# Expert stage: expert-weight matmuls moved to split float32r operands, with the weight buffers laid out anew in SBUF

A Trainium2 kernel in raw Bass, reviewed for correctness before it was run.

## The reference

~~~python
import numpy as np
import jax
import jax.numpy as jnp
def _softmax(x, axis=-1):
    return jax.nn.softmax(x, axis=axis)
def _gelu(x):
    return jax.nn.gelu(x, approximate=True)
def _silu(x):
    return jax.nn.silu(x)
def _sigmoid(x):
    return jax.nn.sigmoid(x)
def _layernorm(x, axis=-1, eps=1e-05):
    m = jnp.mean(x, axis=axis, keepdims=True)
    v = jnp.var(x, axis=axis, keepdims=True)
    return (x - m) / jnp.sqrt(v + eps)
def _scatter_add(tgt, idx, src, axis=0):
    return tgt.at[idx].add(src)
def _segment_sum(src, seg, n):
    return jax.ops.segment_sum(src, seg, n)
kernel_name = 'mk_gnn_ffn_d1_gnn_r8_95a2b8'
def setup_inputs(seed: int=0):
    np.random.seed(seed)
    _w = jnp.asarray
    def _rec_inputs():
        import jax
        import jax.numpy as jnp
        _gk = jax.random.key(seed)
        x = -0.0002117 + 1 * jax.random.normal(jax.random.fold_in(_gk, 1), (12500, 256), jnp.float32)
        src = jax.random.randint(jax.random.fold_in(_gk, 2), (200000,), 0, 12500, jnp.int32)
        dst = jax.random.randint(jax.random.fold_in(_gk, 3), (200000,), 0, 12500, jnp.int32)
        _o = jnp.argsort(dst, stable=True)
        src = src[_o]
        dst = dst[_o]
        edge_weight = jax.random.uniform(jax.random.fold_in(_gk, 12), (200000,), jnp.float32, 0.0, 1)
        return (x, src, dst, edge_weight)
    x, src, dst, edge_weight = _rec_inputs()
    def _L0_gnn_setup():
        import jax, jax.numpy as jnp
        import numpy as np
        N = 12500
        E = 400000
        DI = 256
        DO = 256
        BN_EPS = 1e-05
        def _bn_relu(h, gamma, beta):
            mean = jnp.mean(h, axis=0)
            var = jnp.var(h, axis=0)
            hn = (h - mean) * jax.lax.rsqrt(var + BN_EPS)
            return jax.nn.relu(hn * gamma + beta)
        key = jax.random.key(seed)
        ks = jax.random.split(key, 6)
        x = jax.random.normal(ks[0], (N, DI), dtype=jnp.float32)
        edge_row = jax.random.randint(ks[1], (E,), 0, N, dtype=jnp.int32)
        edge_col = jax.random.randint(ks[2], (E,), 0, N, dtype=jnp.int32)
        edge_vals = jnp.ones((E,), dtype=jnp.float32)
        eps = jnp.zeros((1,), dtype=jnp.float32)
        W1 = jax.random.normal(ks[3], (DI, DO), dtype=jnp.float32) * 0.05
        b1 = jnp.zeros((DO,), dtype=jnp.float32)
        g1 = jnp.ones((DO,), dtype=jnp.float32)
        be1 = jnp.zeros((DO,), dtype=jnp.float32)
        W2 = jax.random.normal(ks[4], (DO, DO), dtype=jnp.float32) * 0.05
        b2 = jnp.zeros((DO,), dtype=jnp.float32)
        g2 = jnp.ones((DO,), dtype=jnp.float32)
        be2 = jnp.zeros((DO,), dtype=jnp.float32)
        return {'x': x, 'edge_row': edge_row, 'edge_col': edge_col, 'edge_vals': edge_vals, 'eps': eps, 'W1': W1, 'b1': b1, 'g1': g1, 'be1': be1, 'W2': W2, 'b2': b2, 'g2': g2, 'be2': be2}
    _L0_gnn_all = _L0_gnn_setup()
    _L0_gnn_in = {k: v for k, v in _L0_gnn_all.items() if k in ('eps', 'W1', 'b1', 'g1', 'be1', 'W2', 'b2', 'g2', 'be2')}
    del _L0_gnn_all
    def _L0_ffn_setup():
        import jax, jax.numpy as jnp
        import numpy as np
        C = 256
        HID = 1024
        E = 8
        TEMP = 1.0
        key = jax.random.key(seed)
        ks = jax.random.split(key, 7)
        x = jax.random.normal(ks[0], (8, 2048, C), dtype=jnp.float32)
        W1 = jax.random.normal(ks[1], (C, HID), dtype=jnp.float32) * 0.02
        b1 = jnp.zeros((HID,), dtype=jnp.float32)
        Wg = jax.random.normal(ks[2], (HID, E), dtype=jnp.float32) * 0.02
        bg = jnp.zeros((E,), dtype=jnp.float32)
        Wd = jax.random.normal(ks[3], (E, HID, C), dtype=jnp.float32) * 0.02
        bd = jnp.zeros((E, C), dtype=jnp.float32)
        return {'x': x, 'W1': W1, 'b1': b1, 'Wg': Wg, 'bg': bg, 'Wd': Wd, 'bd': bd}
    _L0_ffn_all = _L0_ffn_setup()
    _L0_ffn_in = {k: v for k, v in _L0_ffn_all.items() if k in ('W1', 'b1', 'Wg', 'bg', 'Wd', 'bd')}
    del _L0_ffn_all
    return {'x': x, 'src': src, 'dst': dst, 'edge_weight': edge_weight, 'L0_gnn_eps': _L0_gnn_in['eps'], 'L0_gnn_W1': _L0_gnn_in['W1'], 'L0_gnn_b1': _L0_gnn_in['b1'], 'L0_gnn_g1': _L0_gnn_in['g1'], 'L0_gnn_be1': _L0_gnn_in['be1'], 'L0_gnn_W2': _L0_gnn_in['W2'], 'L0_gnn_b2': _L0_gnn_in['b2'], 'L0_gnn_g2': _L0_gnn_in['g2'], 'L0_gnn_be2': _L0_gnn_in['be2'], 'L0_ffn_W1': _L0_ffn_in['W1'], 'L0_ffn_b1': _L0_ffn_in['b1'], 'L0_ffn_Wg': _L0_ffn_in['Wg'], 'L0_ffn_bg': _L0_ffn_in['bg'], 'L0_ffn_Wd': _L0_ffn_in['Wd'], 'L0_ffn_bd': _L0_ffn_in['bd']}
def reference(x, src, dst, edge_weight, L0_gnn_eps, L0_gnn_W1, L0_gnn_b1, L0_gnn_g1, L0_gnn_be1, L0_gnn_W2, L0_gnn_b2, L0_gnn_g2, L0_gnn_be2, L0_ffn_W1, L0_ffn_b1, L0_ffn_Wg, L0_ffn_bg, L0_ffn_Wd, L0_ffn_bd):
    import jax
    import jax.numpy as jnp
    def _L0_gnn_ref(x, edge_row, edge_col, edge_vals, eps, W1, b1, g1, be1, W2, b2, g2, be2):
        import jax, jax.numpy as jnp
        import numpy as np
        N = 12500
        E = 400000
        DI = 256
        DO = 256
        BN_EPS = 1e-05
        def _bn_relu(h, gamma, beta):
            mean = jnp.mean(h, axis=0)
            var = jnp.var(h, axis=0)
            hn = (h - mean) * jax.lax.rsqrt(var + BN_EPS)
            return jax.nn.relu(hn * gamma + beta)
        n = x.shape[0]
        msgs = edge_vals[:, None] * x[edge_col]
        agg = jax.ops.segment_sum(msgs, edge_row, num_segments=n)
        h = (1.0 + eps[0]) * x + agg
        h = _bn_relu(h @ W1 + b1, g1, be1)
        h = _bn_relu(h @ W2 + b2, g2, be2)
        return h
    def _L0_ffn_ref(x, W1, b1, Wg, bg, Wd, bd):
        import jax, jax.numpy as jnp
        import numpy as np
        C = 256
        HID = 1024
        E = 8
        TEMP = 1.0
        orig_shape = x.shape
        xf = x.reshape(-1, orig_shape[-1])
        H = jax.nn.gelu(xf @ W1 + b1, approximate=False)
        probs = jax.nn.softmax((H @ Wg + bg) / TEMP, axis=-1)
        assign = jnp.argmax(probs, axis=-1)
        out = jnp.zeros_like(xf)
        for e in range(Wd.shape[0]):
            y = H @ Wd[e] + bd[e]
            sel = (assign == e)[:, None]
            out = out + jnp.where(sel, probs[:, e:e + 1] * y, 0.0)
        return out.reshape(orig_shape)
    x = x + _L0_gnn_ref(_layernorm(x, axis=-1), src, dst, edge_weight, L0_gnn_eps, L0_gnn_W1, L0_gnn_b1, L0_gnn_g1, L0_gnn_be1, L0_gnn_W2, L0_gnn_b2, L0_gnn_g2, L0_gnn_be2)
    x = x + _L0_ffn_ref(_layernorm(x, axis=-1)[None], L0_ffn_W1, L0_ffn_b1, L0_ffn_Wg, L0_ffn_bg, L0_ffn_Wd, L0_ffn_bd)[0]
    return x
_drawn_inputs = setup_inputs
def setup_inputs(seed=0):
    import zlib
    import numpy as np
    out = dict(_drawn_inputs(seed))
    spreads = {'L0_gnn_b1': (0.0, 0.8),
     'L0_gnn_g1': (1.0, 0.2),
     'L0_gnn_be1': (0.0, 0.1),
     'L0_gnn_b2': (0.0, 0.8),
     'L0_gnn_g2': (1.0, 0.2),
     'L0_gnn_be2': (0.0, 0.1),
     'L0_ffn_b1': (0.0, 0.706),
     'L0_ffn_bg': (0.0, 0.489),
     'L0_ffn_bd': (0.0, 0.692)}
    factors = {'L0_ffn_W1': 3.259, 'L0_ffn_Wg': 3.452, 'L0_ffn_Wd': 3.99}
    for name, (base, spread) in spreads.items():
        noise = np.random.default_rng([zlib.crc32(name.encode()), seed]).standard_normal(out[name].shape)
        drawn = base * np.exp(spread * noise) if base else spread * noise
        out[name] = jnp.asarray(drawn.astype(out[name].dtype))
    for name, factor in factors.items():
        out[name] = (out[name] * factor).astype(out[name].dtype)
    return out
~~~

## The kernel before

This version passed the check below.

Parts that the change does not touch are left out, as marked.

~~~python
from contextlib import ExitStack
import concourse.bass as bass
from concourse import mybir
F32 = mybir.dt.float32
F32R = mybir.dt.float32r
BF16 = mybir.dt.bfloat16
I32 = mybir.dt.int32
ALU = mybir.AluOpType
ACT = mybir.ActivationFunctionType
AX = mybir.AxisListType
P = 128
N = 12500
E = 200000
D = 256
DH = D // P
HID = 1024
KC = HID // P
NE = 8
EPS = 1e-5
CH = 4
CN = CH * P
NCH = -(-N // CN)
NPAD = NCH * CN
LAST = NCH - 1
DUMMY = NPAD
ROWS = NPAD + P
STREAMS = 4
ZRUNS = 16
G = 8
GE = G * P
ETILES = -(-E // P)
EB = -(-ETILES // P)
ECOLS = EB * P
EGROUPS = ECOLS // G
PAIRS = -(-ETILES // (2 * G))
GROUPS = 2 * PAIRS
FULL_BLOCKS = E // (P * P)
REST = E - FULL_BLOCKS * P * P
REST_ROWS = REST // P
REST_LAST = REST % P
CAP = -(-(N + 2 * (P - 1)) // 8) * 8
PAIRS_E = NE // 2
NOWHERE = PAIRS_E * CAP
STRAY = NOWHERE + P
REGION_ROWS = STRAY + CN
PAY_X = HID
PAY_GATE = HID + D
PAY_TOKEN = PAY_GATE + NE
PAY = PAY_TOKEN + 4
NO_TOKEN = 1 << 20
TTILES = N // P + NE
RESIDUAL_AT = 0
TURN_LOGITS_AT = 1
CHOOSE_AT = 1
MOMENTS_AT = 2
COUNT_AT = 3
PLACE_AT = 3
NORMALISE_AT = 4
XN_AT = 5
def ds(start, size):
    return bass.ds(start, size)
class Steps:
# ... lines 63 to 71 left out
ROOT_GUESS = float(0x5F3759DF)
# ... lines 73 to 80 left out
class Memory:
    def __init__(self, nc, ctx, phase):
        self.nc, self.ctx, self.phase = nc, ctx, phase
    def sb(self, name, shape, dt=F32):
        return self.ctx.enter_context(self.nc.sbuf_tensor(f"{self.phase}_{name}", shape, dt))
    def ps(self, name, shape, dt=F32):
        return self.ctx.enter_context(self.nc.psum_tensor(f"{self.phase}_{name}", shape, dt))
    def sem(self, name):
        return self.ctx.enter_context(self.nc.semaphore(f"{self.phase}_{name}"))
def prepare(nc, c, x, src, dst, weight, gnn_eps, table, accs, halves, edge_cols, bases, flag):
    with ExitStack() as ctx:
# ... lines 92 to 147 left out
        with nc.Block() as block:
# ... lines 149 to 218 left out
            def _(dve):
# ... lines 220 to 246 left out
                def turn(i, s, before):
                    steps.restart()
                    dve.wait_ge(x_in[s], 16 * (before + 1) if not isinstance(i, int) or i < LAST else 16 * (before + 2))
                    for j in range(CH):
                        last = dve.bn_stats(stats[:, j, :], xt[:, s, j, :])
# ... lines 252 to 319 left out
def add_edges(nc, c, table, accs, halves, edge_cols, bases, flag):
    with ExitStack() as ctx:
# ... lines 322 to 354 left out
        QUADS = G // 2
        PER = G // STREAMS
# ... lines 357 to 364 left out
        with nc.Block() as block:
            @block.sync
            def _(sp):
                general = sp.value_load(flag[0:1, 0:1], min_val=0, max_val=1)
                def load_rows(i, s):
                    if later(i, 2):
                        sp.wait_ge(rows_done, i - 1)
                    sp.dma_start(rows[:, s, :], halves[:, ds(i * GE, GE)]).then_inc(rows_in[s], 16)
                def group(i, s, fast):
                    load_rows(i, s)
                    if fast:
# ... lines 376 to 378 left out
                        base = sp.value_load(bases[0:1, ds(i, 1)], min_val=0, max_val=N - 1)
                        sp.dma_start(window[:, s, :], table[ds(base, P), :]).then_inc(window_in[s], 16)
                with sp.If(general):
                    all_pairs(sp, lambda i, s: group(i, s, False))
# ... lines 383 to 423 left out
            def _(dve):
                general = dve.value_load(flag[0:1, 0:1], min_val=0, max_val=1)
                steps = Steps(dve, steps_sem)
                def group(i, s, fast):
                    steps.restart()
                    if later(i, 2):
                        dve.wait_ge(sums_done if not fast else mix_done, (QUADS if not fast else 1) * (i - 1))
                    steps.link(dve.tensor_copy(cols[:, s, :, :], edge_cols[:, ds(i, 1), :, :].rearrange("p o a t -> p (o a) t")))
                    target_f, local, wt, node_f = (cols[:, s, a, :] for a in range(4))
# ... lines 433 to 515 left out
            def _(act):
                general = act.value_load(flag[0:1, 0:1], min_val=0, max_val=1)
                def group_mix(i, s):
                    act.wait_ge(mix_done, i + 1)
                    if later(i, 2):
                        act.wait_ge(sums_done, QUADS * (i - 1))
                    act.activation(mix[:, s], ps_mix[:, :, :], ACT.Copy).then_inc(mix_ready, 1)
                def group_sums(i, s):
                    for q in range(QUADS):
                        act.wait_ge(sums_done, QUADS * i + q + 1)
                        if later(i, 2) and q == 0:
                            for k in range(STREAMS):
                                act.wait_ge(added[k], 16 * PER * (i - 1))
                        act.activation(sums[:, s, 2 * q:2 * q + 2, :], ps_sums[:, q, :, :], ACT.Copy).then_inc(sums_ready, 1)
                with act.If(general):
                    all_pairs(act, group_sums)
# ... lines 532 to 553 left out
def linear(nc, c, accs, w1, b1, g1, be1, w2, b2, g2, be2, hid, scale, shift):
    with ExitStack() as ctx:
# ... lines 556 to 593 left out
        with nc.Block() as block:
            @block.sync
            def _(sp):
                for a, (w, vs) in enumerate(((w1, (b1, g1, be1)), (w2, (b2, g2, be2)))):
                    sp.dma_start(w_sb[:, a, :, :], w.rearrange("(k p) o -> p k o", p=P)).then_inc(params_in, 16)
                    for b, v in enumerate(vs):
                        for h in range(DH):
                            sp.dma_start(vec[:, a, b, h:h + 1], v[h * P:(h + 1) * P].rearrange("(p o) -> p o", o=1)).then_inc(params_in, 16)
                def chunk(i, s, before):
# ... lines 603 to 605 left out
                    for k in range(STREAMS):
                        sp.dma_start(parts[:, s, k, :, :],
                                     accs[k][ds(i * CN, CN), :].rearrange("(j p) f -> p j f", p=P)).then_inc(parts_in[s], 16)
                all_chunks(sp, chunk)
            @block.vector
# ... lines 611 to 649 left out
            def _(pe):
                pe.wait_ge(params_in, 16 * 2 * (1 + 3 * DH))
                def turn(i, s):
                    pe.wait_ge(sum_ready, i + 1)
                    if second(i):
                        pe.wait_ge(hT_ready, i - 1)
                    for h in range(DH):
                        for j in range(CH):
                            ins = pe.transpose(ps_t[:, s, h, j * P:(j + 1) * P], parts[:, s, 0, j, h * P:(h + 1) * P], c.ident[:])
                    ins.then_inc(turned, 1)
                def layer(i, s, a, base):
                    pe.wait_ge(hT_ready, base + i + 1)
                    if base or second(i):
                        pe.wait_ge(hid_ready, DH * (base + i - 1))
# ... lines 664 to 684 left out
            def _(act):
                act.wait_ge(params_in, 16 * 2 * (1 + 3 * DH))
                def keep_turned(i, s):
                    act.wait_ge(turned, i + 1)
                    if second(i):
                        act.wait_ge(hid_done, DH * (i - 1))
                    act.activation(hT[:, s], ps_t[:, s], ACT.Copy).then_inc(hT_ready, 1)
                def keep_hidden(i, s, a, base):
                    for o in range(DH):
# ... lines 694 to 697 left out
                def norm(i, s):
                    act.wait_ge(hid_done, DH * (NCH + i - 1))
                    act.sem_inc(act_turn, 1)
                    for k in range(DH):
                        ins = act.activation(hT[:, s, k, :], columns(i, k), ACT.Relu,
                                             scale=sc1[:, k:k + 1], bias=sh1[:, k:k + 1])
                    ins.then_inc(hT_ready, 1)
                keep_turned(0, 0)
                keep_turned(1, 1)
# ... lines 707 to 727 left out
def gate(nc, c, x, w1, b1, wg, bg, wd, hid, expert_w, scale, shift, regions, ends):
    with ExitStack() as ctx:
# ... lines 730 to 808 left out
        PARAMS = 3 + KC
# ... lines 810 to 820 left out
        with nc.Block() as block:
            @block.sync
            def _(sp):
                def load(i):
                    if later(i):
                        sp.wait_ge(residual_ready, i)
                    sp.dma_start(xt[:, 0, :], x[ds(i * CN, P), :]).then_inc(x_in, 16)
                    if is_last(i):
                        part = N - LAST * CN - P
                        sp.dma_start(xt[0:part, 1, :], x[N - part:N, :]).then_inc(x_in, 16)
                    else:
                        sp.dma_start(xt[:, 1:CH, :], x[ds(i * CN + P, CN - P), :].rearrange("(j p) f -> p j f", p=P)).then_inc(x_in, 16)
                load(0)
                sp.dma_start(w_in_pay, w1.rearrange("(k p) o -> p k o", p=P)).then_inc(params_in, 16)
# ... lines 835 to 842 left out
                with sp.Fori(0, NE, 1) as e:
                    for u in range(2):
                        load(LAST - 2 * NE + 2 * e + u)
                    sp.wait_ge(out2_ready, 2 * e + 2)
                    sp.dma_start(expert_w[:, ds(e, 1), :, :].rearrange("p o k f -> p (o k) f"),
                                 wd.rearrange("e (k p) f -> p (e k) f", p=P)[:, ds(e * KC, KC), :]).then_inc(w_in, 16)
                load(LAST)
                sp.wait_ge(w_in, 16 * NE)
            @block.gpsimd
            def _(pool):
# ... lines 853 to 855 left out
                def send(i, s):
                    pool.wait_ge(where_ready, i + 1)
                    pool.wait_ge(x2_copied, i + 1)
                    pool.sem_inc(pool_turn, 1)
                    for j in range(CH):
                        pool.indirect_dma_start(
                            out=regions[:, :],
                            out_offset=bass.IndirectOffsetOnAxis(ap=where_i[:, s, j:j + 1], axis=0),
                            in_=pay[:, s, j, :], in_offset=None,
                        ).then_inc(sent[s], 16)
                def chunk(i, s, before):
# ... lines 867 to 870 left out
                    pool.wait_ge(residual_ready, i + 1)
                    pool.sem_inc(pool_turn, 1)
                    pool.tensor_copy(pay[:, s, :, PAY_X:PAY_X + D], x2[:, s]).then_inc(x2_copied, 1)
                all_chunks(pool, chunk)
# ... lines 875 to 878 left out
            def _(act):
                act.wait_ge(params_in, 16 * PARAMS)
                def second_output(i):
                    if later(i):
                        act.wait_ge(turned_back, i)
                        act.sem_inc(act_turn, 1)
                    for k in range(DH):
                        ins = act.activation(out2[:, k, :], hid[:, ds(i, 1), k, :].rearrange("p o n -> p (o n)"), ACT.Relu,
                                             scale=scale[:, k:k + 1], bias=shift[:, k:k + 1])
                    ins.then_inc(out2_ready, 1)
                def keep_xnT(i, s):
                    act.wait_ge(xn_turned, i + 1)
                    act.activation(xnT_hi[:, s], ps_x[:].rearrange("p c f -> p (c f)").rearrange("p (k n) -> p k n", k=DH),
                                   ACT.Copy).then_inc(xnT_hi_ready, 1)
                def keep_logits(i):
                    act.wait_ge(logit_sum, i + 1)
                    if later(i):
                        act.wait_ge(logit_done, i)
                        act.sem_inc(act_turn, 1)
                    act.activation(gT[:], ps_g[0:2 * NE, :], ACT.Copy).then_inc(logit_kept, 1)
                def chunk(i, s, before):
                    if not is_last(i):
                        second_output(i + 1)
                    for k in range(KC):
                        act.wait_ge(h_done, KC * i + k + 1)
                        act.sem_inc(act_turn, 1)
                        act.activation(act_h[:, k % 2, :], ps_h[:, k % 2, :], ACT.Gelu, bias=b_sb[:, k:k + 1])
                        act.activation(act_hi[:, k % 2, :], ps_h[:, k % 2, :], ACT.Gelu, bias=b_sb[:, k:k + 1]).then_inc(h_ready, 1)
                        if k == 0 and later(i):
                            keep_logits(i - 1)
                        if k == XN_AT and not is_last(i):
                            keep_xnT(i + 1, 1 - s)
                second_output(0)
# ... lines 912 to 915 left out
            def _(dve):
# ... lines 917 to 919 left out
                wg_hi, wg_lo = wg_parts[:, :, 0:NE], wg_parts[:, :, NE:2 * NE]
                steps.link(dve.tensor_copy(w_hi[:], w_in_pay))
                steps.link(dve.tensor_copy(wg_hi, wg_sb[:]))
                steps.link(dve.tensor_tensor(w_lo[:], w_in_pay, w_hi[:].bitcast(F32), ALU.subtract))
                steps.link(dve.tensor_tensor(wg_lo, wg_sb[:], wg_hi.bitcast(F32), ALU.subtract))
                dve.sem_inc(split, 1)
                dve.memset(pay[:, :, :, PAY_TOKEN:PAY], 0.0)
                dve.wait_ge(iotas, 3)
# ... lines 928 to 932 left out
                def residual(i, s):
# ... lines 934 to 937 left out
                    steps.link(dve.tensor_tensor(x2[:, s], xt[:], ps_x[:], ALU.add))
                    dve.sem_inc(residual_ready, 1)
                def moments(i, s):
                    for j in range(CH):
# ... lines 942 to 947 left out
                def normalise(i, s):
                    if later(i):
                        dve.wait_ge(xn_turned, i)
                    for j in range(CH):
                        ins = dve.tensor_scalar(xn[:, j, :], x2[:, s, j, :], mv[:, j, 0:1],
                                                rstd[:, j, 0:1], ALU.subtract, ALU.mult)
                    ins.then_inc(xn_ready, 1)
                def keep_xnT_rest(i, s):
                    dve.wait_ge(xnT_hi_ready, i + 1)
                    dve.sem_inc(dve_turn, 1)
                    dve.tensor_tensor(xnT_lo[:, s], ps_x[:].rearrange("p c f -> p (c f)").rearrange("p (k n) -> p k n", k=DH),
                                      xnT_hi[:, s].bitcast(F32), ALU.subtract).then_inc(xnT_ready, 1)
                def keep_rest(i, k):
                    dve.wait_ge(h_ready, KC * i + k + 1)
                    dve.sem_inc(dve_turn, 1)
                    dve.tensor_tensor(act_lo[:, k % 2, :], act_h[:, k % 2, :], act_hi[:, k % 2, :].bitcast(F32),
                                      ALU.subtract).then_inc(act_lo_ready, 1)
                def keep_back(i, s, k, before):
                    if k == 0 and later(i, 2):
                        dve.wait_ge(sent[s], 16 * CH * before)
                    dve.wait_ge(back_done, KC * i + k + 1)
                    dve.tensor_copy(pay[:, s, :, k * P:(k + 1) * P], ps_b[:, k % 2, :, :]).then_inc(back_ready, 1)
                def choose(i, s):
# ... lines 971 to 973 left out
                    steps.link(dve.tensor_reduce(best[:], logit[:], AX.X, ALU.max))
                    steps.link(dve.tensor_tensor(gates, logit[:], best[:].unsqueeze(2).to_broadcast(wide), ALU.subtract))
                    dve.tensor_copy(pay[:, s, :, PAY_TOKEN], token[:])
                    steps.link(dve.scalar_tensor_tensor(key[:], gates, 0.0, c.rev[:].unsqueeze(1).to_broadcast(wide),
# ... lines 978 to 985 left out
                def find_places(i, s):
# ... lines 987 to 997 left out
                    steps.link(dve.tensor_tensor(first[:], first[:], ps_place[:, CH, :], ALU.add))
                    dve.sem_inc(where_ready, 1)
                def chunk(i, s, before):
                    steps.restart()
                    for k in range(KC):
                        if k > 0:
                            keep_back(i, s, k - 1, before)
                        elif later(i):
                            keep_back(i - 1, 1 - s, KC - 1, None)
                        keep_rest(i, k)
                        if not is_last(i):
                            if k == RESIDUAL_AT:
                                residual(i + 1, 1 - s)
# ... lines 1011 to 1031 left out
                steps.link(dve.tensor_scalar(sign[:], sign[:], 0.5 * (P - 1), -0.5 * (P - 1), ALU.mult, ALU.add))
                steps.link(dve.tensor_tensor(ends[:], first[:], sign[:], ALU.add))
            @block.tensor
            def _(pe):
# ... lines 1036 to 1051 left out
                def back(i, k):
                    pe.wait_ge(h_ready, KC * i + k + 1)
                    if k >= 2 or later(i):
                        pe.wait_ge(back_ready, KC * i + k - 1)
                    for j in range(CH):
                        ins = pe.transpose(ps_b[:, k % 2, j, :], act_h[:, k % 2, j * P:(j + 1) * P], c.ident[:])
                    ins.then_inc(back_done, 1)
                def add_logits(i, k):
                    if k == 0 and later(i):
                        pe.wait_ge(logit_kept, i)
                    pe.wait_ge(act_lo_ready, KC * i + k + 1)
                    pe.sem_inc(pe_turn, 1)
                    pe.matmul(ps_g[0:2 * NE, :], wg_parts[:, k, :], act_hi[:, k % 2, :], start=(k == 0), stop=False)
                    ins = pe.matmul(ps_g[0:2 * NE, :], wg_parts[:, k, :], act_lo[:, k % 2, :], start=False, stop=(k == KC - 1))
                    if k == KC - 1:
                        ins.then_inc(logit_sum, 1)
                def turn_logits(i):
                    pe.wait_ge(logit_kept, i + 1)
                    if later(i):
                        pe.wait_ge(chosen_ready, i)
                        pe.wait_ge(where_ready, i)
                    pe.sem_inc(pe_turn, 1)
                    for j in range(CH):
                        ins = pe.matmul(ps_gate[:, j, :], gT[:, j * P:(j + 1) * P], fold[:], start=True, stop=True)
                    ins.then_inc(logit_done, 1)
                def count(i):
# ... lines 1078 to 1080 left out
                    for j in range(CH + 1):
                        for b in range(min(j, CH)):
                            ins = pe.matmul(ps_place[:, j, :], c.ones16[:], chosen16[:, b, :],
                                            start=(b == 0), stop=(j == CH and b == CH - 1))
                        if j < CH:
                            ins = pe.matmul(ps_place[:, j, :], c.after[:], chosen16[:, j, :], start=(j == 0), stop=True)
                    ins.then_inc(place_done, 1)
                def chunk(i, s, before):
                    for k in range(KC):
                        if k == 0:
                            pe.wait_ge(xnT_ready, i + 1)
                        if k >= 2 or later(i):
                            pe.wait_ge(h_ready, KC * i + k - 1)
                        for q in range(DH):
                            for w, a in ((w_hi, xnT_hi), (w_hi, xnT_lo), (w_lo, xnT_hi)):
                                ins = pe.matmul(ps_h[:, k % 2, :], w[:, q, k * P:(k + 1) * P], a[:, s, q, :],
                                                start=(q == 0 and w is w_hi and a is xnT_hi),
                                                stop=(q == DH - 1 and w is w_lo))
                        ins.then_inc(h_done, 1)
                        if k > 0:
                            back(i, k - 1)
                        elif later(i):
                            back(i - 1, KC - 1)
                        if k == TURN_LOGITS_AT and later(i):
                            turn_logits(i - 1)
                        if k == COUNT_AT and later(i):
                            count(i - 1)
                        if k == XN_AT and not is_last(i):
                            turn_xn(i + 1)
                        if k > 0:
                            add_logits(i, k - 1)
                        elif later(i):
                            add_logits(i - 1, KC - 1)
                        if k == 0 and not is_last(i):
                            turn_back(i + 1)
                turn_back(0)
                turn_xn(0)
                all_chunks(pe, chunk)
                back(LAST, KC - 1)
                add_logits(LAST, KC - 1)
                turn_logits(LAST)
                count(LAST)
def experts(nc, c, w_sb, bd, regions, ends, out):
    SLOTS = 6
    with ExitStack() as ctx:
        m = Memory(nc, ctx, "exp")
        b_sb = m.sb("b_sb", [P, NE, D])
        none = m.sb("none", [P, PAY])
        tile_i = m.sb("tile_i", [P, TTILES], I32)
        tile_f = m.sb("tile_f", [P, TTILES])
        past = m.sb("past", [P, TTILES])
        row = m.sb("row", [P, TTILES])
        expert = m.sb("expert", [P, TTILES])
        row_i = m.sb("row_i", [P, TTILES], I32)
        expert_i = m.sb("expert_i", [P, TTILES], I32)
        first = m.sb("first", [P, NE], I32)
        ntiles = m.sb("ntiles", [P, NE], I32)
        ntiles_f = m.sb("ntiles_f", [P, NE])
        cum = m.sb("cum", [P, NE])
        sign_i = m.sb("sign_i", [P, NE], I32)
        sign = m.sb("sign", [P, NE])
        offset = m.sb("offset", [P, NE])
        expd = m.sb("expd", [P, 2, NE])
        total = m.sb("total", [P, 2, 1])
        prob = m.sb("prob", [P, 2, 1])
        pay = m.sb("pay", [P, SLOTS, PAY])
        hT = m.sb("hT", [P, 2, KC, P])
        res = m.sb("res", [P, 2, D])
        token = m.sb("token", [P, 2, 1], I32)
        ps_t = m.ps("ps_t", [P, 2, KC, P])
        ps_y = m.ps("ps_y", [P, 2, 512])
        w_in = m.sem("w_in")
        iotas = m.sem("iotas")
        none_set = m.sem("none_set")
        none_out = m.sem("none_out")
        table_ready = m.sem("table_ready")
        pay_in = [m.sem(f"pay_in{s}") for s in range(SLOTS)]
        turned = m.sem("turned")
        hT_ready = m.sem("hT_ready")
        total_ready = m.sem("total_ready")
        y_done = m.sem("y_done")
        res_ready = m.sem("res_ready")
        out_done = [m.sem(f"out_done{s}") for s in range(2)]
        pool_turn = m.sem("pool_turn")
        dve_turn = m.sem("dve_turn")
        sp_turn = m.sem("sp_turn")
        steps_sem = m.sem("steps")
        U = SLOTS
        FULL = TTILES // U
        def all_tiles(eng, tile):
            for u in range(U):
                tile(u, u, 0)
            with eng.Fori(1, FULL, 1) as i:
                for u in range(U):
                    tile(U * i + u, u, i)
            for u in range(TTILES - U * FULL):
                tile(U * FULL + u, u, FULL)
        def later(i, by):
            return not isinstance(i, int) or i >= by
        with nc.Block() as block:
            @block.sync
            def _(sp):
                sp.wait_ge(none_set, 1)
                for e in range(NE):
                    end = sp.value_load(ends[0:1, e:e + 1], min_val=0, max_val=NOWHERE - P)
                    sp.dma_start(regions[ds(end, P), :], none[:]).then_inc(none_out, 16)
                sp.dma_start(regions[NOWHERE:NOWHERE + P, :], none[:]).then_inc(none_out, 16)
                sp.dma_start(b_sb[:].rearrange("p e f -> p (e f)"), bd.rearrange("e f -> (e f)").partition_broadcast(P)).then_inc(w_in, 16)
                sp.wait_ge(none_out, 16 * (NE + 1))
                sp.wait_ge(table_ready, 1)
                def tile(i, u, turn):
                    if later(i, SLOTS):
                        sp.wait_ge(res_ready, i - SLOTS + 1)
                        sp.sem_inc(sp_turn, 1)
                    at = sp.value_load(row_i[0:1, ds(i, 1)], min_val=0, max_val=NOWHERE)
                    sp.dma_start(pay[:, u % SLOTS, :], regions[ds(at, P), :]).then_inc(pay_in[u % SLOTS], 16)
                all_tiles(sp, tile)
            @block.gpsimd
            def _(pool):
                pool.iota(tile_i[:], [[1, TTILES]], base=0, channel_multiplier=0).then_inc(iotas, 1)
                pool.iota(first[:], [[CAP, PAIRS_E], [CAP - P, 2]], base=0, channel_multiplier=0).then_inc(iotas, 1)
                pool.iota(sign_i[:], [[0, PAIRS_E], [-2, 2]], base=1, channel_multiplier=0).then_inc(iotas, 1)
                def tile(i, u, turn):
                    pool.wait_ge(res_ready, i + 1)
                    pool.sem_inc(pool_turn, 1)
                    pool.indirect_dma_start(
                        out=out[:, :], out_offset=bass.IndirectOffsetOnAxis(ap=token[:, u % 2, :], axis=0),
                        in_=res[:, u % 2, :], in_offset=None, bounds_check=N - 1, oob_is_err=False,
                    ).then_inc(out_done[u % 2], 16)
                all_tiles(pool, tile)
                pool.wait_ge(out_done[0], 16 * ((TTILES + 1) // 2))
                pool.wait_ge(out_done[1], 16 * (TTILES // 2))
            @block.scalar
            def _(act):
                def tile(i, u, turn):
                    s = u % 2
                    act.wait_ge(turned, i + 1)
                    if later(i, 2):
                        act.wait_ge(y_done, i - 1)
                    act.activation(hT[:, s], ps_t[:, s], ACT.Copy).then_inc(hT_ready, 1)
                    if later(i, 2):
                        act.wait_ge(res_ready, i - 1)
                    act.activation(expd[:, s, :], pay[:, u % SLOTS, PAY_GATE:PAY_GATE + NE], ACT.Exp,
                                   accum_out=total[:, s, :]).then_inc(total_ready, 1)
                all_tiles(act, tile)
            @block.vector
            def _(dve):
                steps = Steps(dve, steps_sem)
                steps.link(dve.memset(none[:], 0.0))
                dve.memset(none[:, PAY_TOKEN:PAY_TOKEN + 1], float(NO_TOKEN)).then_inc(none_set, 1)
                dve.wait_ge(iotas, 3)
                steps.link(dve.tensor_copy(sign[:], sign_i[:]))
                steps.link(dve.tensor_copy(tile_f[:], tile_i[:]))
                steps.link(dve.tensor_tensor(cum[:], ends[:], first[:], ALU.subtract))
                steps.link(dve.tensor_tensor(cum[:], cum[:], sign[:], ALU.mult))
                steps.link(dve.tensor_scalar(cum[:], cum[:], float(P - 1), None, ALU.add))
                steps.link(dve.tensor_copy(ntiles[:], cum[:]))
                steps.link(dve.tensor_scalar(ntiles[:], ntiles[:], 7, None, ALU.arith_shift_right))
                steps.link(dve.tensor_copy(ntiles_f[:], ntiles[:]))
                steps.link(dve.tensor_copy(cum[:], ntiles_f[:]))
                for e in range(1, NE):
                    steps.link(dve.tensor_tensor(cum[:, e:e + 1], cum[:, e:e + 1], cum[:, e - 1:e], ALU.add))
                steps.link(dve.tensor_tensor(offset[:], ntiles_f[:], cum[:], ALU.subtract))
                steps.link(dve.tensor_tensor(offset[:], offset[:], sign[:], ALU.mult))
                steps.link(dve.scalar_tensor_tensor(offset[:], offset[:], float(P), first[:], ALU.mult, ALU.add))
                steps.link(dve.memset(expert[:], 0.0))
                for e in range(NE):
                    steps.link(dve.scalar_tensor_tensor(expert[:], tile_f[:], cum[:, e:e + 1], expert[:], ALU.is_ge, ALU.add))
                steps.link(dve.tensor_scalar(row[:], expert[:], float(NE), float(NOWHERE), ALU.is_equal, ALU.mult))
                for e in range(NE):
                    way = float(P) if e % 2 == 0 else float(-P)
                    steps.link(dve.tensor_scalar(past[:], tile_f[:], way, offset[:, e:e + 1], ALU.mult, ALU.add))
                    steps.link(dve.scalar_tensor_tensor(past[:], expert[:], float(e), past[:], ALU.is_equal, ALU.mult))
                    steps.link(dve.tensor_tensor(row[:], row[:], past[:], ALU.add))
                steps.link(dve.tensor_copy(row_i[:], row[:]))
                steps.link(dve.tensor_scalar(expert_i[:], expert[:], float(NE - 1), None, ALU.min))
                dve.sem_inc(table_ready, 1)
                dve.wait_ge(w_in, 16)
                dve.sem_inc(dve_turn, 1)
                def tile(i, u, turn):
                    s = u % 2
                    steps.restart()
                    e = dve.value_load(expert_i[0:1, ds(i, 1)], min_val=0, max_val=NE - 1)
                    dve.wait_ge(y_done, i + 1)
                    if later(i, 2):
                        dve.wait_ge(out_done[s], 16 * (3 * turn + u // 2))
                    dve.sem_inc(dve_turn, 1)
                    steps.link(dve.tensor_tensor(res[:, s, :], ps_y[:, s, 0:D], b_sb[:, ds(e, 1), :].rearrange("p o f -> p (o f)"), ALU.add))
                    dve.tensor_copy(token[:, s, :], pay[:, u % SLOTS, PAY_TOKEN:PAY_TOKEN + 1])
                    dve.wait_ge(total_ready, i + 1)
                    dve.sem_inc(dve_turn, 1)
                    steps.link(dve.reciprocal(prob[:, s, :], total[:, s, :]))
                    dve.scalar_tensor_tensor(res[:, s, :], res[:, s, :], prob[:, s, :],
                                             pay[:, u % SLOTS, PAY_X:PAY_X + D], ALU.mult, ALU.add).then_inc(res_ready, 1)
                all_tiles(dve, tile)
            @block.tensor
            def _(pe):
                pe.wait_ge(table_ready, 1)
                def turn_tile(i, u, turn):
                    s = u % 2
                    pe.wait_ge(pay_in[u % SLOTS], 16 * (turn + 1))
                    if later(i, 2):
                        pe.wait_ge(hT_ready, i - 1)
                    for k in range(KC):
                        ins = pe.transpose(ps_t[:, s, k, :], pay[:, u % SLOTS, k * P:(k + 1) * P], c.ident[:])
                    ins.then_inc(turned, 1)
                def multiply(i, s):
                    e = pe.value_load(expert_i[0:1, ds(i, 1)], min_val=0, max_val=NE - 1)
                    pe.wait_ge(hT_ready, i + 1)
                    if later(i, 2):
                        pe.wait_ge(res_ready, i - 1)
                    for k in range(KC):
                        ins = pe.matmul(ps_y[:, s, 0:D], hT[:, s, k, :], w_sb[:, ds(e, 1), k, :].rearrange("p o f -> p (o f)"),
                                        start=(k == 0), stop=(k == KC - 1))
                    ins.then_inc(y_done, 1)
                turn_tile(0, 0, 0)
                for u in range(1, U):
                    turn_tile(u, u, 0)
                    multiply(u - 1, (u - 1) % 2)
                with pe.Fori(1, FULL, 1) as i:
                    for u in range(U):
                        turn_tile(U * i + u, u, i)
                        multiply(U * i + u - 1, (u - 1) % 2)
                for u in range(TTILES - U * FULL):
                    turn_tile(U * FULL + u, u, FULL)
                    multiply(U * FULL + u - 1, (u - 1) % 2)
                multiply(TTILES - 1, (TTILES - 1) % 2)
def gnn_ffn(nc, x, src, dst, edge_weight, gnn_eps, gnn_w1, gnn_b1, gnn_g1, gnn_be1, gnn_w2, gnn_b2, gnn_g2, gnn_be2,
            ffn_w1, ffn_b1, ffn_wg, ffn_bg, ffn_wd, ffn_bd, out):
    table = nc.dram_tensor("node_table", [ROWS, D], F32).ap()
    accs = [nc.dram_tensor(f"accumulator{k}", [ROWS, D], F32).ap() for k in range(STREAMS)]
    halves = nc.dram_tensor("target_halves", [2, ECOLS * P], BF16).ap()
    regions = nc.dram_tensor("regions", [REGION_ROWS, PAY], F32).ap()
    with ExitStack() as whole:
        m = Memory(nc, whole, "all")
        c = Constants(m)
        ends = m.sb("ends", [P, NE], I32)
        scale = m.sb("scale", [P, DH])
        shift = m.sb("shift", [P, DH])
        with ExitStack() as ctx:
            e = Memory(nc, ctx, "edges")
            edge_cols = e.sb("cols", [P, EGROUPS, 4, G])
            bases = e.sb("bases", [1, EGROUPS], I32)
            flag = e.sb("flag", [P, 1], I32)
            c.for_edges(e)
            prepare(nc, c, x, src, dst, edge_weight, gnn_eps, table, accs, halves, edge_cols, bases, flag)
            add_edges(nc, c, table, accs, halves, edge_cols, bases, flag)
        with ExitStack() as ctx:
            nodes = Memory(nc, ctx, "nodes").sb("hid", [P, NCH, DH, CN])
            hid = nodes[:]
            expert_w = hid.rearrange("p c h n -> p (c h n)")[:, 0:NE * KC * D].rearrange("p (e k f) -> p e k f", e=NE, k=KC)
            linear(nc, c, accs, gnn_w1, gnn_b1, gnn_g1, gnn_be1, gnn_w2, gnn_b2, gnn_g2, gnn_be2, hid, scale, shift)
            gate(nc, c, x, ffn_w1, ffn_b1, ffn_wg, ffn_bg, ffn_wd, hid, expert_w, scale, shift, regions, ends)
            experts(nc, c, expert_w, ffn_bd, regions, ends, out)
_INS = ['x', 'src', 'dst', 'edge_weight', 'L0_gnn_eps', 'L0_gnn_W1', 'L0_gnn_b1', 'L0_gnn_g1', 'L0_gnn_be1',
        'L0_gnn_W2', 'L0_gnn_b2', 'L0_gnn_g2', 'L0_gnn_be2', 'L0_ffn_W1', 'L0_ffn_b1', 'L0_ffn_Wg', 'L0_ffn_bg',
        'L0_ffn_Wd', 'L0_ffn_bd']
def kernel(**inputs):
    import numpy as _np
    import concourse.bacc as _bacc
    from concourse.bass_utils import run_bass_kernel_spmd as _run
    nc = _bacc.Bacc("TRN2", target_bir_lowering=False, num_devices=1)
    arrays, args = {}, []
    for name in _INS:
        a = _np.ascontiguousarray(inputs[name])
        arrays[f"in_{name}_dram"] = a
        args.append(nc.dram_tensor(f"in_{name}_dram", a.shape, mybir.dt.from_np(a.dtype), kind="ExternalInput").ap())
    args.append(nc.dram_tensor("out_0_dram", [N, D], F32, kind="ExternalOutput").ap())
    gnn_ffn(nc, *args)
    return _run(nc, [arrays], core_ids=[0]).results[0]["out_0_dram"]
~~~

## The change

The change replaces the float32 matmuls of the expert stage by three float32r products per K-tile: high by high, high by low and low by high. This keeps nearly full precision at the faster matmul rate. The scalar engine rounds the weights and the turned activations to their high parts, and the vector engine subtracts to get the low parts. To fit SBUF, the buffer that holds the node activations is released first, and `w_lo` is laid over the float32 weights that it is computed from.

~~~diff
--- before.py
+++ after.py
@@ -1123,9 +1123,11 @@
 def experts(nc, c, w_sb, bd, regions, ends, out):
     SLOTS = 6
     with ExitStack() as ctx:
         m = Memory(nc, ctx, "exp")
+        w_lo = m.sb("w_lo", [P, NE, KC, D], F32R)
         b_sb = m.sb("b_sb", [P, NE, D])
+        w_hi = m.sb("w_hi", [P, NE, KC, D], F32R)
         none = m.sb("none", [P, PAY])
         tile_i = m.sb("tile_i", [P, TTILES], I32)
         tile_f = m.sb("tile_f", [P, TTILES])
         past = m.sb("past", [P, TTILES])
@@ -1143,9 +1145,10 @@
         expd = m.sb("expd", [P, 2, NE])
         total = m.sb("total", [P, 2, 1])
         prob = m.sb("prob", [P, 2, 1])
         pay = m.sb("pay", [P, SLOTS, PAY])
-        hT = m.sb("hT", [P, 2, KC, P])
+        hT_hi = m.sb("hT_hi", [P, 2, KC, P], F32R)
+        hT_lo = m.sb("hT_lo", [P, 2, KC, P], F32R)
         res = m.sb("res", [P, 2, D])
         token = m.sb("token", [P, 2, 1], I32)
         ps_t = m.ps("ps_t", [P, 2, KC, P])
         ps_y = m.ps("ps_y", [P, 2, 512])
@@ -1155,8 +1158,11 @@
         none_out = m.sem("none_out")
         table_ready = m.sem("table_ready")
         pay_in = [m.sem(f"pay_in{s}") for s in range(SLOTS)]
         turned = m.sem("turned")
+        w_hi_ready = m.sem("w_hi_ready")
+        w_split = m.sem("w_split")
+        hT_hi_ready = m.sem("hT_hi_ready")
         hT_ready = m.sem("hT_ready")
         total_ready = m.sem("total_ready")
         y_done = m.sem("y_done")
         res_ready = m.sem("res_ready")
@@ -1211,14 +1217,16 @@
                 pool.wait_ge(out_done[0], 16 * ((TTILES + 1) // 2))
                 pool.wait_ge(out_done[1], 16 * (TTILES // 2))
             @block.scalar
             def _(act):
+                for e in range(NE):
+                    act.activation(w_hi[:, e], w_sb[:, e], ACT.Copy).then_inc(w_hi_ready, 1)
                 def tile(i, u, turn):
                     s = u % 2
                     act.wait_ge(turned, i + 1)
                     if later(i, 2):
                         act.wait_ge(y_done, i - 1)
-                    act.activation(hT[:, s], ps_t[:, s], ACT.Copy).then_inc(hT_ready, 1)
+                    act.activation(hT_hi[:, s], ps_t[:, s], ACT.Copy).then_inc(hT_hi_ready, 1)
                     if later(i, 2):
                         act.wait_ge(res_ready, i - 1)
                     act.activation(expd[:, s, :], pay[:, u % SLOTS, PAY_GATE:PAY_GATE + NE], ACT.Exp,
                                    accum_out=total[:, s, :]).then_inc(total_ready, 1)
@@ -1254,13 +1262,24 @@
                     steps.link(dve.tensor_tensor(row[:], row[:], past[:], ALU.add))
                 steps.link(dve.tensor_copy(row_i[:], row[:]))
                 steps.link(dve.tensor_scalar(expert_i[:], expert[:], float(NE - 1), None, ALU.min))
                 dve.sem_inc(table_ready, 1)
+                for e in range(NE):
+                    dve.wait_ge(w_hi_ready, e + 1)
+                    dve.tensor_tensor(w_lo[:, e], w_sb[:, e], w_hi[:, e].bitcast(F32), ALU.subtract).then_inc(w_split, 1)
                 dve.wait_ge(w_in, 16)
                 dve.sem_inc(dve_turn, 1)
+                def keep_rest(i, s):
+                    dve.wait_ge(hT_hi_ready, i + 1)
+                    if later(i, 2):
+                        dve.wait_ge(y_done, i - 1)
+                    dve.sem_inc(dve_turn, 1)
+                    dve.tensor_tensor(hT_lo[:, s], ps_t[:, s], hT_hi[:, s].bitcast(F32), ALU.subtract).then_inc(hT_ready, 1)
                 def tile(i, u, turn):
                     s = u % 2
                     steps.restart()
+                    if not isinstance(i, int) or i + 1 < TTILES:
+                        keep_rest(i + 1, 1 - s)
                     e = dve.value_load(expert_i[0:1, ds(i, 1)], min_val=0, max_val=NE - 1)
                     dve.wait_ge(y_done, i + 1)
                     if later(i, 2):
                         dve.wait_ge(out_done[s], 16 * (3 * turn + u // 2))
@@ -1271,12 +1290,14 @@
                     dve.sem_inc(dve_turn, 1)
                     steps.link(dve.reciprocal(prob[:, s, :], total[:, s, :]))
                     dve.scalar_tensor_tensor(res[:, s, :], res[:, s, :], prob[:, s, :],
                                              pay[:, u % SLOTS, PAY_X:PAY_X + D], ALU.mult, ALU.add).then_inc(res_ready, 1)
+                keep_rest(0, 0)
                 all_tiles(dve, tile)
             @block.tensor
             def _(pe):
                 pe.wait_ge(table_ready, 1)
+                pe.wait_ge(w_split, NE)
                 def turn_tile(i, u, turn):
                     s = u % 2
                     pe.wait_ge(pay_in[u % SLOTS], 16 * (turn + 1))
                     if later(i, 2):
@@ -1289,10 +1310,11 @@
                     pe.wait_ge(hT_ready, i + 1)
                     if later(i, 2):
                         pe.wait_ge(res_ready, i - 1)
                     for k in range(KC):
-                        ins = pe.matmul(ps_y[:, s, 0:D], hT[:, s, k, :], w_sb[:, ds(e, 1), k, :].rearrange("p o f -> p (o f)"),
-                                        start=(k == 0), stop=(k == KC - 1))
+                        for h, w in ((hT_hi, w_hi), (hT_hi, w_lo), (hT_lo, w_hi)):
+                            ins = pe.matmul(ps_y[:, s, 0:D], h[:, s, k, :], w[:, ds(e, 1), k, :].rearrange("p o f -> p (o f)"),
+                                            start=(k == 0 and h is hT_hi and w is w_hi), stop=(k == KC - 1 and h is hT_lo))
                     ins.then_inc(y_done, 1)
                 turn_tile(0, 0, 0)
                 for u in range(1, U):
                     turn_tile(u, u, 0)
@@ -1330,9 +1352,11 @@
             hid = nodes[:]
             expert_w = hid.rearrange("p c h n -> p (c h n)")[:, 0:NE * KC * D].rearrange("p (e k f) -> p e k f", e=NE, k=KC)
             linear(nc, c, accs, gnn_w1, gnn_b1, gnn_g1, gnn_be1, gnn_w2, gnn_b2, gnn_g2, gnn_be2, hid, scale, shift)
             gate(nc, c, x, ffn_w1, ffn_b1, ffn_wg, ffn_bg, ffn_wd, hid, expert_w, scale, shift, regions, ends)
-            experts(nc, c, expert_w, ffn_bd, regions, ends, out)
+        with ExitStack() as ctx:
+            expert_w = Memory(nc, ctx, "nodes").sb("expert_w", [P, NE, KC, D])[:]
+        experts(nc, c, expert_w, ffn_bd, regions, ends, out)
 _INS = ['x', 'src', 'dst', 'edge_weight', 'L0_gnn_eps', 'L0_gnn_W1', 'L0_gnn_b1', 'L0_gnn_g1', 'L0_gnn_be1',
         'L0_gnn_W2', 'L0_gnn_b2', 'L0_gnn_g2', 'L0_gnn_be2', 'L0_ffn_W1', 'L0_ffn_b1', 'L0_ffn_Wg', 'L0_ffn_bg',
         'L0_ffn_Wd', 'L0_ffn_bd']
 def kernel(**inputs):
~~~

## The check

The check is the build for the chip, then a run in the instruction-level simulator with its race detector on. The run must end, and the outputs must be finite and agree with the reference within bounds. The ways it can end:

A. it passes
B. a data race: two accesses to the same memory (SBUF, PSUM or DRAM) that nothing orders, a PSUM bank conflict among them
C. a semaphore race: a wait that different increments can meet, or an increment or clear that is not ordered with a wait and can change what the wait sees
D. deadlock or hang: instructions wait on each other for ever, whether the build finds the cycle, the simulator stops, or the run times out
E. NaN or inf turns up in an output or on the way
F. wrong values: finite, but they differ from the reference by more than the check allows
G. a read of memory that was never written or still holds another tile's data, or an access out of bounds
H. the build refuses the kernel: no space, an operand or instruction that the hardware rules do not allow, or a check of the builder such as low-precision accumulation
I. the chip stops the program with an error

## The review, before the run

**Overlay of the weights.** This place deserves the least trust. The gate stage loads the weights through a view of `nodes_hid`. They are then read through a new tensor, `Memory(nc, ctx, "nodes").sb("expert_w", ...)`, which nothing writes and whose context closes before `experts` runs.
- The overlay relies on three allocations starting at one address: `hid` (102400 B), `expert_w` (65536 B) and `w_lo` (65536 B, the first allocation in `experts`). A stack allocator gives that.
- The order e, k, f matches the old view, so the bytes are the same.
- `b_sb` follows at 64 KiB and `w_hi` at 72 KiB, so neither touches the live weights.
- The open question is whether the builder or simulator objects to reading these bytes through another, already released tensor. No line shown closes it.

**Splitting the weights.** The scalar engine writes `w_hi[:, e]` and increments `w_hi_ready`. The vector engine waits for `e + 1` and only then overwrites `w_sb[:, e]` through `w_lo[:, e]`, an exact elementwise in-place subtract. The tensor engine waits `pe.wait_ge(w_split, NE)`, which is 8 increments against 8. The first scalar read relies on `sp.wait_ge(w_in, 16 * NE)` in the gate stage and on ordering at the end of a block. Earlier phases rely on that too: `linear` starts loading over old buffers at once.

**`hT_hi` and `hT_lo`.** Slot s is reused two tiles later.
- The scalar engine waits `y_done >= i - 1`, so the multiply of tile i-2 is done. That multiply waited on `hT_ready`, so the vector read of the old `hT_hi` is done too.
- `keep_rest` waits on the same `y_done` count before it writes `hT_lo`.
- For `hT_hi` and `hT_lo` the multiply waits only on `hT_ready`, now raised by the vector engine, and gets `hT_hi` transitively. The gate's chunk reads `xnT_hi` after `xnT_ready` in the same way.

**`ps_t` and `ps_y`.** Each `ps_t` slot is 4 KiB, two banks; each `ps_y` slot is one bank. The scalar engine reads a slot, then the vector engine reads it after `hT_hi_ready`, then the tensor engine rewrites it after `hT_ready >= i - 1`. The two readers never overlap on a bank, and the next tile uses the other two banks.

**Counts.** TTILES is 97 + 8 = 105, with U = 6, FULL = 17 and a tail of 3. `keep_rest` runs once before the loop and in tiles 0 to 103, which is 105 times. Loop index 101 calls `keep_rest(102)`, and the guard stops the last call. The slots stay aligned because U is even.

**Deadlock.** Vector tile i first needs `hT_hi` of tile i+1. That needs `turned` at i+2 and `y_done` at i. The tensor order is turn(i), multiply(i-1), turn(i+1), multiply(i), so neither needs vector tile i. The scalar engine's previous `exp` needs `res_ready >= i - 1`, vector tile i-2. Payload tile i+1 needs only `res_ready >= i - 4`. There is no cycle.

**Space.** The stage takes 139264 B for the two weight parts and the bias, 5168 for `none`, 31008 for `pay`, 16384 for the two activation parts, 2048 for `res` and about 3.5 KB of small tables: about 197400 B. The Trainium skill's page "SBUF — State Buffer" gives about 208 KiB usable, 212992 B. About 15 KB is left for the constants, whose sizes are not shown.

**Operands and numerics.** Both matmul operands are F32R and were written as F32R. The subtract takes one PSUM input. `start` is set only on the first of 24 products and `stop` only on the last. Dropping low by low is harmless, and the gate already uses this split. The dynamic expert index was already used on the moving operand.

**Remaining doubt on races.** `keep_rest` has the `dve_turn` increment after its waits, but the scalar tile and the multiply have none. The scalar engine now depends transitively on the vector read. `turned` supplies that order as well, since the turn waited on `hT_ready`.

Chances: A 61%, B 10%, C 1%, D 2%, E 3%, F 4%, G 10%, H 8%, I 1%.

Forecast: A

## The result

The version read memory that it had not written, or went out of bounds.

~~~text
RuntimeError: Attempt to read data for sbuf tensor nodes_expert_w (id: 110) accessed memory that's potentially conflicting with
  - nodes_hid (line 85, 
~~~

## The repair

A later version passed the same check. Against the failing version:

~~~diff
--- before.py
+++ after.py
@@ -1154,31 +1154,36 @@
         ps_y = m.ps("ps_y", [P, 2, 512])
         w_in = m.sem("w_in")
         iotas = m.sem("iotas")
         none_set = m.sem("none_set")
         none_out = m.sem("none_out")
         table_ready = m.sem("table_ready")
         pay_in = [m.sem(f"pay_in{s}") for s in range(SLOTS)]
         turned = m.sem("turned")
         w_hi_ready = m.sem("w_hi_ready")
+        part_ready = m.sem("part_ready")
         w_split = m.sem("w_split")
         hT_hi_ready = m.sem("hT_hi_ready")
         hT_ready = m.sem("hT_ready")
         total_ready = m.sem("total_ready")
         y_done = m.sem("y_done")
         res_ready = m.sem("res_ready")
         out_done = [m.sem(f"out_done{s}") for s in range(2)]
         pool_turn = m.sem("pool_turn")
         dve_turn = m.sem("dve_turn")
         sp_turn = m.sem("sp_turn")
         steps_sem = m.sem("steps")
         U = SLOTS
         FULL = TTILES // U
+        def half_of(w, n):
+            return w[:, n // 2, ds(n % 2 * (KC // 2), KC // 2), :].rearrange("p k f -> p (k f)")
+        def part(n):
+            return hT_hi[:, n % 2].rearrange("p k q -> p (k q)")
         def all_tiles(eng, tile):
             for u in range(U):
                 tile(u, u, 0)
             with eng.Fori(1, FULL, 1) as i:
                 for u in range(U):
                     tile(U * i + u, u, i)
             for u in range(TTILES - U * FULL):
                 tile(U * FULL + u, u, FULL)
         def later(i, by):
@@ -1214,18 +1219,22 @@
                         in_=res[:, u % 2, :], in_offset=None, bounds_check=N - 1, oob_is_err=False,
                     ).then_inc(out_done[u % 2], 16)
                 all_tiles(pool, tile)
                 pool.wait_ge(out_done[0], 16 * ((TTILES + 1) // 2))
                 pool.wait_ge(out_done[1], 16 * (TTILES // 2))
             @block.scalar
             def _(act):
                 for e in range(NE):
                     act.activation(w_hi[:, e], w_sb[:, e], ACT.Copy).then_inc(w_hi_ready, 1)
+                for n in range(2 * NE):
+                    if n >= 2:
+                        act.wait_ge(w_split, n - 1)
+                    act.activation(part(n), half_of(w_sb, n), ACT.Copy).then_inc(part_ready, 1)
                 def tile(i, u, turn):
                     s = u % 2
                     act.wait_ge(turned, i + 1)
                     if later(i, 2):
                         act.wait_ge(y_done, i - 1)
                     act.activation(hT_hi[:, s], ps_t[:, s], ACT.Copy).then_inc(hT_hi_ready, 1)
                     if later(i, 2):
                         act.wait_ge(res_ready, i - 1)
                     act.activation(expd[:, s, :], pay[:, u % SLOTS, PAY_GATE:PAY_GATE + NE], ACT.Exp,
@@ -1257,21 +1266,21 @@
                 steps.link(dve.tensor_scalar(row[:], expert[:], float(NE), float(NOWHERE), ALU.is_equal, ALU.mult))
                 for e in range(NE):
                     way = float(P) if e % 2 == 0 else float(-P)
                     steps.link(dve.tensor_scalar(past[:], tile_f[:], way, offset[:, e:e + 1], ALU.mult, ALU.add))
                     steps.link(dve.scalar_tensor_tensor(past[:], expert[:], float(e), past[:], ALU.is_equal, ALU.mult))
                     steps.link(dve.tensor_tensor(row[:], row[:], past[:], ALU.add))
                 steps.link(dve.tensor_copy(row_i[:], row[:]))
                 steps.link(dve.tensor_scalar(expert_i[:], expert[:], float(NE - 1), None, ALU.min))
                 dve.sem_inc(table_ready, 1)
-                for e in range(NE):
-                    dve.wait_ge(w_hi_ready, e + 1)
-                    dve.tensor_tensor(w_lo[:, e], w_sb[:, e], w_hi[:, e].bitcast(F32), ALU.subtract).then_inc(w_split, 1)
+                for n in range(2 * NE):
+                    dve.wait_ge(part_ready, n + 1)
+                    dve.tensor_tensor(half_of(w_lo, n), half_of(w_sb, n), part(n).bitcast(F32), ALU.subtract).then_inc(w_split, 1)
                 dve.wait_ge(w_in, 16)
                 dve.sem_inc(dve_turn, 1)
                 def keep_rest(i, s):
                     dve.wait_ge(hT_hi_ready, i + 1)
                     if later(i, 2):
                         dve.wait_ge(y_done, i - 1)
                     dve.sem_inc(dve_turn, 1)
                     dve.tensor_tensor(hT_lo[:, s], ps_t[:, s], hT_hi[:, s].bitcast(F32), ALU.subtract).then_inc(hT_ready, 1)
                 def tile(i, u, turn):
@@ -1290,19 +1299,20 @@
                     dve.sem_inc(dve_turn, 1)
                     steps.link(dve.reciprocal(prob[:, s, :], total[:, s, :]))
                     dve.scalar_tensor_tensor(res[:, s, :], res[:, s, :], prob[:, s, :],
                                              pay[:, u % SLOTS, PAY_X:PAY_X + D], ALU.mult, ALU.add).then_inc(res_ready, 1)
                 keep_rest(0, 0)
                 all_tiles(dve, tile)
             @block.tensor
             def _(pe):
                 pe.wait_ge(table_ready, 1)
-                pe.wait_ge(w_split, NE)
+                pe.wait_ge(w_hi_ready, NE)
+                pe.wait_ge(w_split, 2 * NE)
                 def turn_tile(i, u, turn):
                     s = u % 2
                     pe.wait_ge(pay_in[u % SLOTS], 16 * (turn + 1))
                     if later(i, 2):
                         pe.wait_ge(hT_ready, i - 1)
                     for k in range(KC):
                         ins = pe.transpose(ps_t[:, s, k, :], pay[:, u % SLOTS, k * P:(k + 1) * P], c.ident[:])
                     ins.then_inc(turned, 1)
                 def multiply(i, s):
@@ -1347,20 +1357,18 @@
             c.for_edges(e)
             prepare(nc, c, x, src, dst, edge_weight, gnn_eps, table, accs, halves, edge_cols, bases, flag)
             add_edges(nc, c, table, accs, halves, edge_cols, bases, flag)
         with ExitStack() as ctx:
             nodes = Memory(nc, ctx, "nodes").sb("hid", [P, NCH, DH, CN])
             hid = nodes[:]
             expert_w = hid.rearrange("p c h n -> p (c h n)")[:, 0:NE * KC * D].rearrange("p (e k f) -> p e k f", e=NE, k=KC)
             linear(nc, c, accs, gnn_w1, gnn_b1, gnn_g1, gnn_be1, gnn_w2, gnn_b2, gnn_g2, gnn_be2, hid, scale, shift)
             gate(nc, c, x, ffn_w1, ffn_b1, ffn_wg, ffn_bg, ffn_wd, hid, expert_w, scale, shift, regions, ends)
-        with ExitStack() as ctx:
-            expert_w = Memory(nc, ctx, "nodes").sb("expert_w", [P, NE, KC, D])[:]
         experts(nc, c, expert_w, ffn_bd, regions, ends, out)
 _INS = ['x', 'src', 'dst', 'edge_weight', 'L0_gnn_eps', 'L0_gnn_W1', 'L0_gnn_b1', 'L0_gnn_g1', 'L0_gnn_be1',
         'L0_gnn_W2', 'L0_gnn_b2', 'L0_gnn_g2', 'L0_gnn_be2', 'L0_ffn_W1', 'L0_ffn_b1', 'L0_ffn_Wg', 'L0_ffn_bg',
         'L0_ffn_Wd', 'L0_ffn_bd']
 def kernel(**inputs):
     import numpy as _np
     import concourse.bacc as _bacc
     from concourse.bass_utils import run_bass_kernel_spmd as _run
     nc = _bacc.Bacc("TRN2", target_bir_lowering=False, num_devices=1)
~~~

## Which parts matter

Each of these was run through the same check:

- only the part of the repair at lines 1356 to 1357 (from `with ExitStack() as ctx:`) of the failing version: was refused by the build ("DOES NOT COMPILE: (TensorTensor: I-5496)Source Kernel "kernel:"File "kernel.py",line 1268 [INTERNAL_ERROR] [NCC_IBIR228] State buffer allocation failed: total size of tensors that need to be allocated in state buffer to execute I-5496 exceeds state buffer per-partition capacity. / Total accessed bytes per partition: 233480 / Tensor details:")
- the repair without its part at lines 1223 to 1223 (from `def tile(i, u, turn):`) of the failing version: deadlocked ("DeadlockException: Deadlock detected! / simulate(): machine quiescent with 24 timeline(s) still parked — deadlock: /   core 0 I-4984: parked on SemWait { wait: SyncWait { sync_type: semaphore, id: 212, ant_name: Some("exp_res_ready"), wait_mode: sem_ge_reg, wait_value: None, wait_reg: Some("SP_tmp_4981") }, receive_overhead_ns: 0 }")
- the repair without its part at lines 1266 to 1268 (from `for e in range(NE):`) of the failing version: was refused by the build ("DOES NOT COMPILE: (TensorTensor: I-5526)Source Kernel "kernel:"File "kernel.py",line 1277 [INTERNAL_ERROR] [NCC_IBIR228] State buffer allocation failed: total size of tensors that need to be allocated in state buffer to execute I-5526 exceeds state buffer per-partition capacity. / Total accessed bytes per partition: 233480 / Tensor details:")
- the repair without its part at lines 1299 to 1299 (from `pe.wait_ge(w_split, NE)`) of the failing version: failed with a data race ("RaceCondition: Single-core race (core 0) / WRITE(exp_hT_hi) without proper synchronization with prior op READ(exp_hT_hi) which is DVE instruction #5000, but this WRITE is only synchronized with DVE instructions through #4999. / Prior Instruction I-5554 : DVE TensorTensor wait:S[exp_part_ready]>=15 out=[dt.float32r@exp_w_lo_set+14336:[[16384, 128], [1, 1024]]] in=[dt.float32@nodes_hid_set+14336:[[25600, 128], [1, 1024]], dt.float32@exp_hT_hi_set:[[2048, 128], [1, 1024]]] op=AluOpType.subtract  update:S[exp_w_split]++1")
- only the part of the repair at lines 1163 to 1163 (from `w_split = m.sem("w_split")`) of the failing version: read memory that it had not written, or went out of bounds, as before
- only the part of the repair at lines 1176 to 1176 (from `def all_tiles(eng, tile):`) of the failing version: read memory that it had not written, or went out of bounds, as before

## Why

**The fault.** Two lines cause it: `with ExitStack() as ctx:` and `expert_w = Memory(nc, ctx, "nodes").sb("expert_w", [P, NE, KC, D])[:]`. They open a new tensor, `nodes_expert_w`, which no instruction writes. The weights reach SBUF in the gate stage through `sp.dma_start(expert_w[:, ds(e, 1), :, :]...`, where `expert_w` is a view of `nodes_hid`. In code order the first read through the new name is `act.activation(w_hi[:, e], w_sb[:, e], ACT.Copy)` at `e` = 0, because the vector subtract waits on `w_hi_ready`. The message names `nodes_expert_w` as the tensor read and `nodes_hid` as the first conflict, before the text is cut off. By that message the addresses overlap, and the simulator still counts those bytes as `nodes_hid`'s.

**What removes it.** Deleting the two lines makes `experts` read through the `nodes_hid` view, the name that the DMA wrote. No other repair line changes the name behind `w_sb`. Each of the two added parts tried alone, the `part_ready` semaphore and the `half_of`/`part` helpers, left the read failing as before.

The repaired `experts` call still runs after the context of `nodes_hid` has closed, and it passes. Reading a released tensor is therefore not what the check objects to.

The deletion alone was refused by the build, so no run shows it clearing the read by itself. The refusal is at line 1268, the subtract with `w_lo`, `w_sb` and `w_hi`. `nodes_hid` is 25·2·512·4 = 102400 bytes per partition, and the other two are 8·8·256·4 = 65536 each. That makes 233472, eight short of the printed 233480; the eight are not explained. The Trainium skill's page "SBUF — State Buffer" gives 224 KiB active, 229376 bytes. With `nodes_expert_w` the same sum is 196608, and the failing version did build. The build adds up one instruction's tensors in full, although `w_lo` is meant to lie over `w_sb`.

**The rest of the repair pays for that deletion.**
- The new vector loop takes the high part from `hT_hi` in 16 halves: 102400 + 65536 + 8192 = 176128. With the old subtract kept, the build refused with the same 233480.
- The new scalar loop fills those halves and raises `part_ready`. Without it the run deadlocked. In code order the vector engine comes to `dve.wait_ge(part_ready, n + 1)` before any tile and is never released, so `res_ready` stays 0. The sync engine loads tiles 0 to 5 without that wait. It then parks at `sp.wait_ge(res_ready, i - SLOTS + 1)`, which asks for 1 at tile 6.
- The new tensor waits order the borrowing of `hT_hi`. The scalar engine's last half, n = 15, waits only for `w_split` ≥ 14, so it has seen subtracts 0 to 13. The subtract for n = 14 (wait `part_ready` ≥ 15, offset 14336 = 14·1024) still reads slot 0. Tile 0 then writes that slot after `turned`. With the old wait for 8, `turned` proves too little, and the run without this part raced there. With 16 it covers every subtract.

The `w_hi_ready` wait on the tensor engine was removed together with that one, so no run shows whether it is needed.

**Cure or silence.** The layout e, k, f is the same under both names. If both tensors start at the same byte, the deletion changes only the name for the values read. It satisfies the ownership rule; nothing shown says that wrong weights were being read. The printed message is cut off after `line 85, `, and no address is printed. That both tensors start at the same byte is therefore inferred.

## On a chip

Probably only the checker objects: if `nodes_expert_w` and `nodes_hid` start at the same address, the scalar engine reads exactly the bytes that the gate's DMA wrote, in the same order. This rests on the code; the equal start is not printed, and a different start would give wrong weights. No chip run is shown.

## The review in hindsight

The review named the cause and chose another letter. It called the overlay the place that "deserves the least trust", described the new tensor as one "which nothing writes", and left "The open question is whether the builder or simulator objects to reading these bytes through another, already released tensor". It then gave A 61% and G 10%.

The step that went wrong is the weighing. "The order e, k, f matches the old view, so the bytes are the same" is not contradicted by anything shown, but whether the checker follows bytes or named tensors was never settled, and G still got only 10%. The code already showed the risk. The DMA that writes the weights goes through a view of `nodes_hid`. The tensor `nodes_expert_w` is made on one line, nothing writes it, and its reads begin at the scalar engine's first instruction in `experts`. The earlier version, which passed, read through the view of `hid`. An admitted gap on the first instruction of the new path deserved far more weight.

"Already released" pointed at the wrong property, since the repaired version also reads a released tensor.

The space estimate agrees with the failing version having got past the build. The passing repair keeps the `keep_rest` loop, its counts and the `y_done` waits unchanged, so those checks stand.

## What to carry to other kernels

When a change opens a new tensor over bytes that an earlier tensor wrote, look for a write through the new name before its first read; without one the simulator refused the read here, although the layout agreed. Keep reading through the name that did the writing, and check that no later tensor over those bytes is written before the last such read of them. Then add up the full sizes of all tensors in each single instruction, because the build did not credit the overlay here. If a buffer is borrowed as scratch for a prologue, check that the wait ahead of its first normal use counts every borrowed read: a count of 8 where 16 were issued raced here.
